# Two-layer conditioned token mixer with gated low-rank expert adapters

A Trainium2 kernel in raw Bass, and a series of changes to it. Each change is traced through the code, then its result is given.

The kernel takes 16 tiles of 128 rows in `G` = 4 groups of `TG` = 4, and overlaps layer 0 of group `i` with layer 1 of group `i - 1` in `phase1(i, ...)` and `phase2(i, ...)`. A prologue computes conditioned mixing weights into `mixT`, and the first `phase1` also prepares transposed weights through the `late` list, dealt out over the four tiles as `shares`. The PE writes the eight banks of `ps`. ACT makes most of the rounded high parts and DVE subtracts to get the low parts, Pool adds the bias terms to x in `xb`, and the sync queue loads and stores tiles. Every cross-engine order comes from hand-written semaphores, and those of the repeated phases have counts that grow with the group and tile index.

## The inputs

The reference program's inputs, by name, type and shape:

~~~text
x: float32 [64, 32, 512]
cond_128: float32 [64, 128]
fside_S_0: float32 [32]
L0_cond_W0: float32 [128, 128]
L0_cond_b0: float32 [128]
L0_cond_W1: float32 [128, 128]
L0_cond_b1: float32 [128]
L0_cond_W2: float32 [128, 8]
L0_cond_b2: float32 [8]
L0_cond_weight: float32 [8, 32, 32, 1]
L0_cond_bias_k: float32 [8, 32]
L0_ffn_gate_w: float32 [8, 512]
L0_ffn_base_w: float32 [512, 512]
L0_ffn_base_b: float32 [512]
L0_ffn_lora_A: float32 [8, 16, 512]
L0_ffn_lora_B: float32 [8, 512, 16]
L1_cond_weight: float32 [32, 8, 9]
L1_cond_c_weight: float32 [32, 128]
L1_ffn_router_w: float32 [4, 512]
L1_ffn_A: float32 [4, 16, 512]
L1_ffn_B: float32 [4, 512, 16]
~~~

## The kernel

This version passes the check below. Parts that the changes do not touch are left out, as marked.

~~~python
from contextlib import ExitStack
import concourse.bass as bass
from concourse import mybir
F32 = mybir.dt.float32
F32R = mybir.dt.float32r
ALU = mybir.AluOpType
ACT = mybir.ActivationFunctionType
AX_X = mybir.AxisListType.X
def two_layer_mixer(nc: bass.Bass, x, cond, fside, W0, b0, W1, b1, W2, b2, mix_w, mix_b,
                    gate_w, base_w, base_b, lora_A, lora_B, conv_w, ctx_w, router_w, A1, B1, out):
    P = 128
    NB, C, D = x.shape
    TT = NB * C // P
    BT = P // C
    TG = 4
    G = TT // TG
    DC = D // P
    CD = cond.shape[1]
    K0 = W2.shape[1]
    E0, R, _ = lora_A.shape
    ER0 = E0 * R
    LG = ER0 + E0
    E1 = router_w.shape[0]
    ER1 = E1 * R
    PJ = ER1 + E1
    CI, TAPS = conv_w.shape[1:]
    PAD = TAPS // 2
    TA = 5
    TB = TAPS - TA
# ... lines 30 to 34 left out
    with ExitStack() as ctx:
        def sb(name, shape, dt=F32):
            return ctx.enter_context(nc.sbuf_tensor(name, shape, dt))
        def sem(name):
            return ctx.enter_context(nc.semaphore(name))
# ... lines 40 to 117 left out
        def gate_tiles(n, e):
            return dict(top=sb(f"top{n}", [P, TG]), above=sb(f"above{n}", [P, TG, e, 2, e]),
                        eq=sb(f"eq{n}", [P, TG, e, e]), rank=sb(f"rank{n}", [P, TG, e]),
                        dif=sb(f"dif{n}", [P, TG, e]), ex=sb(f"ex{n}", [P, TG, e]),
                        kept=sb(f"kept{n}", [P, TG, e]), tot=sb(f"tot{n}", [P, TG]),
                        inv=sb(f"inv{n}", [P, TG]), w=sb(f"w{n}", [P, TG, e]))
        gate0 = gate_tiles(0, E0)
        gate1 = gate_tiles(1, E1)
        ps = ctx.enter_context(nc.psum_tensor("ps", [P, 8, 512], F32))
        TP0, TP1, ZA, ZB, PR, Y = 0, 1, 2, 3, 4, 5
        MISC = 3
# ... lines 129 to 169 left out
        def base_unit(c):
            return dict(need=[(in_base, 16)], n=D, hi=base_h[:, c, :], lo=base_l[:, c, :],
                        moves=[(o * P, base_s[:, o, c * P:(c + 1) * P]) for o in range(DC)])
        def ctxw_unit():
            return dict(need=[(in_ctx, 16)], moves=[(0, ctxw_s[:, :])], full=ctxwT[:, :], n=P)
        def lb_unit():
            return dict(need=[(inner_ok, 1)], n=D, hi=lb_h[:, :], lo=lb_l[:, :], spread=DC,
                        moves=[(o * P, lb_s[:, o, :, :].rearrange("p e r -> p (e r)")) for o in range(DC)])
# ... lines 178 to 183 left out
        def tap_unit(k0, k1):
            return dict(need=[(tap_ok, TAPS)], n=(k1 - k0) * P,
                        hi=tap_h[:, k0:k1, :].rearrange("p k e -> p (k e)"),
                        lo=tap_l[:, k0:k1, :].rearrange("p k e -> p (k e)"),
                        moves=[((k - k0) * P, tapm[:, k, :]) for k in range(k0, k1)])
        def b1e_unit():
            return dict(need=[(inner_ok, 3)], n=D, hi=b1e_h[:, :], lo=b1e_l[:, :], spread=DC,
                        moves=[(o * P, b1e_s[:, o, :, :, :].rearrange("p a e r -> p (a e r)"))
                               for o in range(DC)])
# ... lines 193 to 197 left out
        units += [tap_unit(k, k + 3) for k in range(0, TAPS, 3)] + [b1e_unit()]
        N1 = len(units)
        PREP_BANKS = (TP1, ZA, Y, Y + 1, Y + 2)
        for n, u in enumerate(units):
            u["bank"] = PREP_BANKS[(n - N1 + 2) % len(PREP_BANKS)]
            before = [m for m in range(n) if units[m]["bank"] == u["bank"]]
            u["after"] = before[-1] + 1 if before else 0
            u["his"] = sum("hi" in v for v in units[:n + 1])
            u["src"] = ps[:, u["bank"], 0:u["n"]]
            if "spread" in u:
                u["src"] = u["src"].rearrange("p (o q) -> p q o", o=u["spread"])
                u["hi"], u["lo"] = (v.rearrange("p (q o) -> p q o", o=u["spread"]) for v in (u["hi"], u["lo"]))
        NBASE, NCTX, NPJ = DC, DC + 1, DC + 2 + 2 * DC
        late = list(range(N1))
        late.append("pj_sum")
        late.insert(late.index(NCTX) + 2, "ctx")
        late.insert(late.index(NBASE) + 1, "base_sum")
        shares = [late[len(late) * t // TG:len(late) * (t + 1) // TG] for t in range(TG)]
        def copy_mix_blocks(copy, quads, tiles):
            for q in quads:
                for j in range(BT):
                    src = ps[q * C:(q + 1) * C, PR, :].rearrange("p (m n) -> p m n", n=NB)[:, :, j:NB:BT][:, :, tiles]
                    last = copy(mixT[j * C:(j + 1) * C, tiles, j * C + q:(j + 1) * C:BT], src.rearrange("p m n -> p n m"))
            return last
        def mw_half(where, half, a):
            rows = slice(half * ER1, (half + 1) * ER1)
            if where is ps:
                return ps[rows, TP1, 0:TG // 2 * P].rearrange("p (q n) -> p q n", n=P)
            return mwT[rows, :].rearrange("p (q a n) -> p q a n", a=2, n=P)[:, :, a, :]
        block = ctx.enter_context(nc.Block())
        @block.sync
        def _(sp):
            def load_x(g, t):
                sp.dma_start(xr[:, t, :], x_h[g, t]).then_inc(x_in[t], 16)
            def refill(g):
                for t in range(TG):
                    sp.wait_ge(c0_mm, TG * (g - 1) + t + 1)
                    sp.wait_ge(xb_ok, TG * (g - 1) + t + 1)
                    load_x(g, t)
            def store(g):
                for t in range(TG):
                    sp.wait_ge(out_ok, TG * (g + 1) + t + 1)
                    sp.dma_start(out_h[g, t], outb[:, t, :]).then_inc(out_done[t], 16)
            sp.dma_start(cond_s[:, :], cond).then_inc(in_cond, 16)
            sp.dma_start(w0_s[:, :], W0).then_inc(in_w0, 16)
            sp.dma_start(b0_s[:, :], b0.rearrange("(p a) -> p a", a=1)).then_inc(in_b0, 16)
            sp.dma_start(mixw_s[:, :], mix_w.rearrange("k o i a -> k (o i a)")).then_inc(in_mixw, 16)
            sp.dma_start(w1_s[:, :], W1).then_inc(in_w1, 16)
            sp.dma_start(b1_s[:, :], b1.rearrange("(p a) -> p a", a=1)).then_inc(in_b1, 16)
            sp.dma_start(w2_s[:, :], W2).then_inc(in_w2, 16)
            sp.dma_start(b2_s[:, :], b2.rearrange("(a k) -> a k", a=1)).then_inc(in_b2, 16)
            sp.dma_start(la_s[:, :], lora_A.rearrange("e r d -> (e r) d")).then_inc(in_lg, 16)
            sp.dma_start(gw_s[:, :], gate_w).then_inc(in_lg, 16)
            load_x(0, 0)
            sp.dma_start(mixb_s[:, :, :], mix_b.unsqueeze(1).to_broadcast([K0, BT, C])).then_inc(in_mixb, 16)
            sp.dma_start(base_s[:, :, :], base_w.rearrange("(o p) d -> p o d", p=P)).then_inc(in_base, 16)
            load_x(0, 1)
            sp.dma_start(ctxw_s[:, :], ctx_w.partition_broadcast(BT)).then_inc(in_ctx, 16)
            load_x(0, 2)
            sp.dma_start(lb_in, lora_B.rearrange("e (p o) r -> p e (o r)", p=P)).then_inc(in_lb, 16)
            load_x(0, 3)
            sp.dma_start(a1_s[0:ER1, PAD:PAD + D], A1.rearrange("e r d -> (e r) d")).then_inc(in_a1, 16)
            sp.dma_start(a1_s[ER1:PJ, PAD:PAD + D], router_w).then_inc(in_a1, 16)
            sp.dma_start(conv_s[:, :, :], conv_w.partition_broadcast(BT)).then_inc(in_conv, 16)
            sp.dma_start(fside_s[:, :], fside.rearrange("(p a) -> p a", a=1).partition_broadcast(BT)).then_inc(in_fside, 16)
            sp.dma_start(b1e_in, B1.rearrange("e (p o) r -> p e (o r)", p=P)).then_inc(in_b1e, 16)
            for t in range(TG):
                sp.sem_inc(out_done[t], 16)
            refill(1)
            with nc.sync.Fori(1, G - 1) as i:
                refill(i + 1)
                store(i - 1)
            store(G - 2)
            store(G - 1)
            for t in range(TG):
                sp.wait_ge(out_done[t], 16 * (G + 1))
        @block.gpsimd
        def _(pool):
            nc.gpsimd.memset(warm[:, :], 0.0).then_inc(warm_ok, 1)
            nc.gpsimd.memset(ident[:, :], 0.0).then_inc(const_step, 1)
            pool.wait_ge(const_step, 1)
            nc.gpsimd.affine_select(out=ident[:, :], in_=ident[:, :], compare_op=ALU.not_equal, fill=1.0,
                                    base=0, pattern=[[-1, P]], channel_multiplier=1).then_inc(consts, 1)
            nc.gpsimd.memset(ones[:, :], 1.0).then_inc(consts, 1)
            nc.gpsimd.memset(mixw3.bitcast(F32), 0.0).then_inc(mixw3_zero, 1)
            nc.gpsimd.memset(att3[:, :, :], 0.0).then_inc(att3_zero, 1)
            nc.gpsimd.memset(mixT[:, :, :], 0.0).then_inc(mix_zero, 1)
            nc.gpsimd.memset(ones_r[:, :].bitcast(F32), 1.0).then_inc(consts, 1)
            nc.gpsimd.memset(lower[:, :, :], 1.0).then_inc(const_step, 1)
            pool.wait_ge(const_step, 2)
            nc.gpsimd.affine_select(out=lower[:, :, :], in_=lower[:, :, :], compare_op=ALU.is_gt, fill=0.0,
                                    base=0, pattern=[[1, E0], [-1, E0]], channel_multiplier=0).then_inc(consts, 1)
            nc.gpsimd.memset(a1_s[:, 0:PAD], 0.0)
            nc.gpsimd.memset(a1_s[:, PAD + D:D + 2 * PAD], 0.0).then_inc(pad_ok, 1)
            nc.gpsimd.memset(same_group[:, :], 1.0).then_inc(const_step, 1)
            pool.wait_ge(const_step, 3)
            nc.gpsimd.affine_select(out=same_group[:, :], in_=same_group[:, :], compare_op=ALU.is_ge, fill=0.0,
                                    base=0, pattern=[[-CI, P // CI]], channel_multiplier=1).then_inc(const_step, 1)
            pool.wait_ge(const_step, 4)
            nc.gpsimd.affine_select(out=same_group[:, :], in_=same_group[:, :], compare_op=ALU.is_ge, fill=0.0,
                                    base=CI - 1, pattern=[[CI, P // CI]], channel_multiplier=-1).then_inc(const_step, 1)
            pool.dma_start(baseb_s[:, :], base_b.partition_broadcast(P)).then_inc(in_baseb, 16)
            pool.wait_ge(in_lb, 16)
            nc.gpsimd.tensor_copy(lb_s[:, :, :, :], lb_in.rearrange("p e (o r) -> p o e r", r=R)).then_inc(inner_ok, 1)
            pool.wait_ge(const_step, 5)
            pool.wait_ge(in_conv, 16)
# ... lines 304 to 309 left out
            for n in range(2):
                nc.gpsimd.tensor_copy(b1e_s[:, :, n, :, :],
                                      b1e_in.rearrange("p e (o r) -> p o e r", r=R)).then_inc(inner_ok, 1)
            def bias_x(i, t, l1):
                pool.wait_ge(x_in[t], 16 * (i + 1))
                if l1:
                    pool.wait_ge(x1_ok, TG * (i - 1) + t + 1)
                nc.gpsimd.tensor_tensor(xb[:, t, :], xr[:, t, :], baseb_s[:, :], ALU.add).then_inc(xb_step, 1)
                pool.wait_ge(bias_ok, TG * i + t + 1)
                pool.wait_ge(xb_step, TG * i + t + 1)
                nc.gpsimd.tensor_tensor(xb[:, t, :], xb[:, t, :], xb_b[:, :], ALU.add).then_inc(xb_ok, 1)
            def context(p, after):
                if after:
                    pool.wait_ge(pj_ok, p)
                nc.gpsimd.tensor_tensor(pj_ctx[:, :, :], pj_sum[:, :].unsqueeze(1).to_broadcast([P, TG, PJ]),
                                        ctxbias[:, bass.ds(TG * p, TG)].unsqueeze(2).to_broadcast([P, TG, PJ]),
                                        ALU.mult).then_inc(pj_ctx_ok, 1)
            pool.wait_ge(in_baseb, 16)
            for t in range(TG):
                bias_x(0, t, False)
            pool.wait_ge(sum_ok, 3)
            pool.wait_ge(ctx_ok, 1)
            context(0, False)
# ... lines 333 to 337 left out
        def _(act):
            def prep(n):
                u = units[n]
                if "hi" in u:
                    act.wait_ge(prep_mm, n + 1)
                    nc.scalar.activation(u["hi"], u["src"], ACT.Copy).then_inc(prep_hi, 1)
            act.wait_ge(warm_ok, 1)
            nc.scalar.activation(warm[:, :], warm[:, :], ACT.Gelu)
            act.wait_ge(in_b0, 16)
            act.wait_ge(h1_mm, 1)
            nc.scalar.activation(h1T[:, :], ps[:, MISC, 0:NB], ACT.Gelu, bias=b0_s[:, :]).then_inc(h1_ok, 1)
            act.wait_ge(in_b1, 16)
            act.wait_ge(h2_mm, 1)
            nc.scalar.activation(h2T[:, :], ps[:, MISC, 0:NB], ACT.Gelu, bias=b1_s[:, :]).then_inc(h2_ok, 1)
            act.wait_ge(att_max, 1)
            nc.scalar.activation(att_e[:, :], ps[0:NB, Y, 0:K0], ACT.Exp, bias=att_m[:, :],
                                 accum_out=att_s[:, :]).then_inc(att_exp, 1)
            for n, u in enumerate(lg_units):
                act.wait_ge(lgT_mm, n + 1)
                nc.scalar.activation(u["full"], u["src"], ACT.Copy).then_inc(lg_ok, 1)
            act.wait_ge(mixw_mm, 1)
            act.wait_ge(mix_zero, 1)
            for tiles in (slice(0, TG), slice(TG, TT)):
                copy_mix_blocks(nc.scalar.copy, (0, 1), tiles).then_inc(mixw_a, 1)
            act.wait_ge(sum_mm, 1)
            nc.scalar.activation(lg_sum[:, :], ps[:, MISC, 0:LG], ACT.Copy).then_inc(sum_ok, 1)
            def late_step(n):
                if n == "base_sum":
                    act.wait_ge(sum_mm, 2)
                    nc.scalar.activation(base_sum[:, :], ps[:, MISC, 0:D], ACT.Copy).then_inc(sum_ok, 1)
                elif n == "pj_sum":
                    act.wait_ge(sum_mm, 3)
                    nc.scalar.activation(pj_sum[:, :], ps[:, MISC, 0:PJ], ACT.Copy).then_inc(sum_ok, 1)
                elif n != "ctx":
                    prep(n)
            def bias_term(i, t, first):
                if not first:
                    act.wait_ge(xb_ok, TG * i + t)
                nc.scalar.activation(xb_b[:, :], base_sum[:, :], ACT.Copy,
                                     scale=mixbias[:, bass.ds(TG * i + t, 1)]).then_inc(bias_ok, 1)
            def keep_x1(i, t):
                act.wait_ge(out_ok, TG * (i - 1) + t + 1)
                act.wait_ge(x1_ok, TG * (i - 1) + t + 1)
                nc.scalar.activation(x1p[:, t, :], x1[:, t, :], ACT.Copy).then_inc(x1p_ok, 1)
            def phase1(i, l0, l1, shares=None):
                p = i - 1
                for t in range(TG):
                    if l0:
                        act.wait_ge(c0_mm, TG * i + t + 1)
                        nc.scalar.activation(c0f[:, t, :], ps[:, TP0, :], ACT.Copy).then_inc(c0_full, 1)
                    for n in (shares[t] if shares else ()):
                        late_step(n)
                    if l1:
                        if t + 1 < TG:
                            act.wait_ge(x1T_mm, TG * p + t + 2)
                            nc.scalar.activation(x1Th[:, (t + 1) % 2, :], ps[:, TP1, :], ACT.Copy).then_inc(x1T_hi, 1)
                        act.wait_ge(za_mm, TG * p + t + 1)
                        nc.scalar.activation(zh[:, t, 0:TA, :].rearrange("p k e -> p (k e)"),
                                             ps[:, ZA, 0:TA * PJ], ACT.Copy).then_inc(za_hi, 1)
                        act.wait_ge(zb_mm, TG * p + t + 1)
                        nc.scalar.activation(zh[:, t, TA:TAPS, :].rearrange("p k e -> p (k e)"),
                                             ps[:, ZB, 0:TB * PJ], ACT.Copy).then_inc(zb_hi, 1)
                        keep_x1(i, t)
                        if l0:
                            bias_term(i, t, False)
                    if shares and t:
                        act.wait_ge(mixb_ok, 1)
                        bias_term(0, t - 1, t == 1)
            def phase2(i, l0, l1):
                if l0:
                    act.wait_ge(dif0_ok, i + 1)
                    nc.scalar.activation(gate0["ex"][:, :, :], gate0["dif"][:, :, :], ACT.Exp).then_inc(ex0_ok, 1)
                if not l1:
                    bias_term(0, TG - 1, False)
                if l1:
                    act.wait_ge(dif1_ok, i)
                    nc.scalar.activation(gate1["ex"][:, :, :], gate1["dif"][:, :, :], ACT.Exp).then_inc(ex1_ok, 1)
                if l0:
                    act.wait_ge(lwT_mm, i + 1)
                    nc.scalar.activation(lwTh[:, :], ps[:, TP0, :], ACT.Copy).then_inc(lwT_hi, 1)
                if l1:
                    act.wait_ge(mwT_mm, i)
                    for a in range(2):
                        nc.scalar.activation(mw_half(mwT, 0, a), mw_half(ps, a, a), ACT.Copy).then_inc(mwT_hi, 1)
                if l0:
                    act.wait_ge(x1T_mm, TG * i + 1)
                    nc.scalar.activation(x1Th[:, 0, :], ps[:, TP1, :], ACT.Copy).then_inc(x1T_hi, 1)
            phase1(0, True, False, shares)
            phase2(0, True, False)
            with nc.scalar.Fori(1, G) as i:
                phase1(i, True, True)
# ... lines 429 to 432 left out
        def _(dve):
            def prep(n):
                u = units[n]
                if "hi" in u:
                    dve.wait_ge(prep_hi, u["his"])
                    nc.vector.tensor_tensor(u["lo"], u["src"], u["hi"].bitcast(F32), ALU.subtract).then_inc(prep_ok, 1)
                else:
                    dve.wait_ge(prep_mm, n + 1)
                    nc.vector.tensor_copy(u["full"], u["src"]).then_inc(prep_ok, 1)
            dve.wait_ge(condT_mm, 1)
            nc.vector.tensor_copy(condT[:, :], ps[:, MISC, 0:NB]).then_inc(condT_ok, 1)
            dve.wait_ge(in_mixw, 16)
            dve.wait_ge(mixw3_zero, 1)
            for n in range(2):
                nc.vector.tensor_copy(mixw3[32 * n:32 * n + K0, :], mixw_s).then_inc(mixw3_hi, 1)
            dve.wait_ge(mixw3_hi, 1)
            nc.vector.tensor_tensor(mixw3[64:64 + K0, :], mixw_s, mixw3[0:K0, :].bitcast(F32),
                                    ALU.subtract).then_inc(mixw3_ok, 1)
            dve.wait_ge(att_mm, 1)
            nc.vector.reduce_max(att_m[:, :], ps[0:NB, Y, 0:K0], AX_X, negate=True).then_inc(att_max, 1)
            dve.wait_ge(att_exp, 1)
            nc.vector.reciprocal(att_r[:, :], att_s[:, :]).then_inc(att_inv, 1)
            dve.wait_ge(att_inv, 1)
            dve.wait_ge(att3_zero, 1)
            nc.vector.tensor_scalar(att3[:, :, 0:K0], att_e[:, :].unsqueeze(1).to_broadcast([NB, 3, K0]),
                                    att_r[:, 0:1], None, ALU.mult).then_inc(att_ok, 1)
            dve.wait_ge(attT_mm, 1)
            nc.vector.tensor_copy(att3T[0:64 + K0, :], ps[0:64 + K0, MISC, 0:NB]).then_inc(att3_hi, 1)
            dve.wait_ge(att3_hi, 1)
            nc.vector.tensor_tensor(att3T[32:32 + K0, :], ps[32:32 + K0, MISC, 0:NB],
                                    att3T[32:32 + K0, :].bitcast(F32), ALU.subtract).then_inc(att3_ok, 1)
            nc.vector.tensor_copy(attT[:, :], ps[0:K0, MISC, 0:NB]).then_inc(attT_ok, 1)
            dve.wait_ge(mixw_mm, 1)
            dve.wait_ge(mix_zero, 1)
            for tiles in (slice(0, TG), slice(TG, TT)):
                copy_mix_blocks(nc.vector.tensor_copy, (2, 3), tiles).then_inc(mixw_v, 1)
            dve.wait_ge(mixb_mm, 1)
            for j in range(BT):
                last = nc.vector.tensor_copy(mixbias[j * C:(j + 1) * C, :], ps[j * C:(j + 1) * C, Y + 1, j:NB:BT])
            last.then_inc(mixb_ok, 1)
            dve.wait_ge(consts, 4)
            dve.wait_ge(mixb_ok, 1)
            dve.wait_ge(sum_ok, 1)
            def gates(i, g, logits, e, scale, step_sem, dif_ok, ex_ok, n0, out_w):
                count = [0]
                def step(ins):
                    count[0] += 1
                    ins.then_inc(step_sem, 1)
                    dve.wait_ge(step_sem, n0 + count[0])
# ... lines 482 to 487 left out
                nc.vector.tensor_tensor(g["dif"][:, :, :], logits,
                                        g["top"][:, :].unsqueeze(2).to_broadcast([P, TG, e]),
                                        ALU.subtract).then_inc(dif_ok, 1)
                low = lower[:, 0:e, 0:e].unsqueeze(1).to_broadcast([P, TG, e, e])
                step(nc.vector.tensor_tensor(above[:, :, :, 1, :], g["eq"][:, :, :, :], low, ALU.mult))
# ... lines 493 to 502 left out
            GATE_STEPS = 7
            def minus_hi(lo, bank, hi):
                return nc.vector.tensor_tensor(lo, bank, hi.bitcast(F32), ALU.subtract)
            def late_step(n):
                if n == "ctx":
                    dve.wait_ge(ctx_mm, 1)
                    dve.wait_ge(in_fside, 16)
                    for j in range(BT):
                        rows = slice(j * C, (j + 1) * C)
                        last = nc.vector.tensor_scalar(ctxbias[rows, :], ps[rows, MISC, j:NB:BT],
                                                       fside_s[rows, 0:1], None, ALU.add)
                    last.then_inc(ctx_ok, 1)
                elif n not in ("base_sum", "pj_sum"):
                    prep(n)
            def phase1(i, l0, l1, shares=None):
                p = i - 1
                for t in range(TG):
                    if l0:
                        dve.wait_ge(c0_full, TG * i + t + 1)
                        nc.vector.tensor_copy(c0h[:, t, :], c0f[:, t, :]).then_inc(c0_hi, 1)
                        dve.wait_ge(c0_hi, TG * i + t + 1)
                        minus_hi(c0l[:, t, :], c0f[:, t, :], c0h[:, t, :]).then_inc(c0_lo, 1)
                    for n in (shares[t] if shares else ()):
                        late_step(n)
                    if l1:
                        if t + 1 < TG:
                            dve.wait_ge(x1T_hi, TG * p + t + 2)
                            minus_hi(x1Tl[:, (t + 1) % 2, :], ps[:, TP1, :], x1Th[:, (t + 1) % 2, :]).then_inc(x1T_lo, 1)
                        dve.wait_ge(za_hi, TG * p + t + 1)
                        minus_hi(zl[:, t, 0:TA, :].rearrange("p k e -> p (k e)"), ps[:, ZA, 0:TA * PJ],
                                 zh[:, t, 0:TA, :].rearrange("p k e -> p (k e)")).then_inc(za_lo, 1)
                        dve.wait_ge(zb_hi, TG * p + t + 1)
                        minus_hi(zl[:, t, TA:TAPS, :].rearrange("p k e -> p (k e)"), ps[:, ZB, 0:TB * PJ],
                                 zh[:, t, TA:TAPS, :].rearrange("p k e -> p (k e)")).then_inc(zb_lo, 1)
                    if l0:
                        dve.wait_ge(lg_mm, TG * i + t + 1)
                        nc.vector.scalar_tensor_tensor(out=lgs[:, t, :], in0=lg_sum[:, :],
                                                       scalar=mixbias[:, bass.ds(TG * i + t, 1)],
                                                       in1=ps[:, PR, 0:LG], op0=ALU.mult, op1=ALU.add).then_inc(lg_out, 1)
            def phase2(i, l0, l1):
                p = i - 1
                if l0:
                    dve.wait_ge(lg_out, TG * (i + 1))
                    gates(i + 1, gate0, lgs[:, :, ER0:LG], E0, SCALE0, gate0_step, dif0_ok, ex0_ok,
                          GATE_STEPS * i, None)
                    nc.vector.tensor_tensor(lw[:, :, :].rearrange("p t (e r) -> p t e r", r=R),
                                            lgs[:, :, 0:ER0].rearrange("p t (e r) -> p t e r", r=R),
                                            gate0["w"][:, :, :].unsqueeze(3).to_broadcast([P, TG, E0, R]),
                                            ALU.mult).then_inc(lw_ok, 1)
                if l1:
                    dve.wait_ge(pj_mm, i)
                    dve.wait_ge(pj_ctx_ok, i)
                    nc.vector.tensor_tensor(pj[:, :, :], ps[:, PR, 0:TG * PJ].rearrange("p (t e) -> p t e", e=PJ),
                                            pj_ctx[:, :, :], ALU.add).then_inc(pj_ok, 1)
                    dve.wait_ge(pj_ok, i)
                    gates(i, gate1, pj[:, :, ER1:PJ], E1, SCALE1, gate1_step, dif1_ok, ex1_ok,
                          GATE_STEPS * p, None)
                    nc.vector.tensor_tensor(mw[:, :, :].rearrange("p t (e r) -> p t e r", r=R),
                                            pj[:, :, 0:ER1].rearrange("p t (e r) -> p t e r", r=R),
                                            gate1["w"][:, :, :].unsqueeze(3).to_broadcast([P, TG, E1, R]),
                                            ALU.mult).then_inc(mw_ok, 1)
                if l0:
                    dve.wait_ge(lwT_hi, i + 1)
                    minus_hi(lwTl[:, :], ps[:, TP0, :], lwTh[:, :]).then_inc(lwT_lo, 1)
                def make_x1(t):
                    dve.wait_ge(y_mm, TG * i + t + 1)
                    dve.wait_ge(xb_ok, TG * i + t + 1)
                    if l1:
                        dve.wait_ge(x1p_ok, TG * p + t + 1)
                    nc.vector.tensor_tensor(x1[:, t, :], ps[:, y_bank[t], :], xb[:, t, :], ALU.add).then_inc(x1_ok, 1)
                def make_out(t):
                    dve.wait_ge(d_mm, TG * p + t + 1)
                    dve.wait_ge(x1p_ok, TG * p + t + 1)
                    dve.wait_ge(out_done[t], 16 * i)
                    nc.vector.tensor_tensor(outb[:, t, :], ps[:, ZA + t % 2, :], x1p[:, t, :], ALU.add).then_inc(out_ok, 1)
                if l0:
                    for t in range(TG - 1):
                        make_x1(t)
                if l1:
                    for a in range(2):
                        dve.wait_ge(mwT_hi, 2 * p + a + 1)
                        minus_hi(mw_half(mwT, 1, a), mw_half(ps, a, a), mw_half(mwT, 0, a)).then_inc(mwT_lo, 1)
                    make_out(0)
                    make_out(1)
                if l0:
                    dve.wait_ge(x1T_hi, TG * i + 1)
                    minus_hi(x1Tl[:, 0, :], ps[:, TP1, :], x1Th[:, 0, :]).then_inc(x1T_lo, 1)
                if l0:
                    make_x1(TG - 1)
                if l1:
                    make_out(2)
                    make_out(3)
            dve.sem_inc(out_ok, TG)
            phase1(0, True, False, shares)
            phase2(0, True, False)
            with nc.vector.Fori(1, G) as i:
                phase1(i, True, True)
                phase2(i, True, True)
            phase1(G, False, True)
            phase2(G, False, True)
        @block.tensor
        def _(pe):
            KB = (4, 1, 2, 2, 3)
            def prep(n):
                u = units[n]
                for s, v in u["need"]:
                    pe.wait_ge(s, v)
                if u["after"]:
                    pe.wait_ge(prep_ok, u["after"])
                elif u["bank"] == Y + 1:
                    pe.wait_ge(mixb_ok, 1)
                transposes(u).then_inc(prep_mm, 1)
            def transposes(u):
                for col, src in u["moves"]:
                    rows, cols = src.shape
                    last = nc.tensor.transpose(ps[0:cols, u["bank"], col:col + rows], src, ident[0:rows, 0:rows])
                return last
            def keep_busy(n):
                for _ in range(n):
                    nc.tensor.matmul(ps[:, Y + 2, 0:P], ident[:, :], ident[:, :], start=True, stop=True)
            pe.wait_ge(consts, 1)
            keep_busy(KB[0])
            pe.wait_ge(in_cond, 16)
            nc.tensor.transpose(ps[:, MISC, 0:NB], cond_s[:, :], ident[0:NB, 0:NB]).then_inc(condT_mm, 1)
            keep_busy(KB[1])
            pe.wait_ge(in_w0, 16)
            pe.wait_ge(condT_ok, 1)
            nc.tensor.matmul(ps[:, MISC, 0:NB], w0_s[:, :], condT[:, :], start=True, stop=True).then_inc(h1_mm, 1)
            keep_busy(KB[2])
            pe.wait_ge(in_w1, 16)
            pe.wait_ge(h1_ok, 1)
            nc.tensor.matmul(ps[:, MISC, 0:NB], w1_s[:, :], h1T[:, :], start=True, stop=True).then_inc(h2_mm, 1)
            keep_busy(KB[3])
            pe.wait_ge(consts, 2)
            pe.wait_ge(in_b2, 16)
            nc.tensor.matmul(ps[0:NB, Y, 0:K0], ones[0:1, 0:NB], b2_s[:, :], start=True, stop=False)
            pe.wait_ge(in_w2, 16)
            pe.wait_ge(h2_ok, 1)
            nc.tensor.matmul(ps[0:NB, Y, 0:K0], h2T[:, :], w2_s[:, :], start=False, stop=True).then_inc(att_mm, 1)
            keep_busy(KB[4])
            pe.wait_ge(att_ok, 1)
            nc.tensor.transpose(ps[0:96, MISC, 0:NB], att3[:, :, :].rearrange("b n k -> b (n k)"),
                                ident[0:NB, 0:NB]).then_inc(attT_mm, 1)
            pe.wait_ge(in_lg, 32)
            for u in lg_units:
                transposes(u).then_inc(lgT_mm, 1)
            pe.wait_ge(mixw3_ok, 1)
            pe.wait_ge(mixw3_hi, 2)
            pe.wait_ge(att3_ok, 1)
            for m in range(C * C // P):
                last = nc.tensor.matmul(ps[:, PR, m * NB:(m + 1) * NB], mixw3[0:64 + K0, m * P:(m + 1) * P],
                                        att3T[0:64 + K0, :], start=True, stop=True)
            last.then_inc(mixw_mm, 1)
            pe.wait_ge(in_mixb, 16)
            pe.wait_ge(attT_ok, 1)
            nc.tensor.matmul(ps[:, Y + 1, 0:NB], mixb_s[:, :, :].rearrange("k j o -> k (j o)"), attT[:, :],
                             start=True, stop=True).then_inc(mixb_mm, 1)
            pe.wait_ge(lg_ok, 2)
            for c in range(DC):
                last = nc.tensor.matmul(ps[:, MISC, 0:LG], ones[:, :], lgT[:, c, :], start=c == 0, stop=c == DC - 1)
            last.then_inc(sum_mm, 1)
            pe.wait_ge(mixw_a, 1)
            pe.wait_ge(mixw_v, 1)
            def hi_lo(dst, stationary, moving, start=True, stop=True):
                n = len(stationary)
                for c in range(n):
                    (sh, sl), (mh, ml) = stationary[c], moving[c]
                    nc.tensor.matmul(dst, sh, mh, start=start and c == 0, stop=False)
                    end = stop and c == n - 1
                    last = nc.tensor.matmul(dst, sh, ml, start=False, stop=end and sl is None)
                    if sl is not None:
                        last = nc.tensor.matmul(dst, sl, mh, start=False, stop=end)
                return last
            def transpose_x1(t):
                for c in range(DC):
                    last = nc.tensor.transpose(ps[:, TP1, c * P:(c + 1) * P], x1[:, t, c * P:(c + 1) * P], ident[:, :])
                last.then_inc(x1T_mm, 1)
# ... lines 680 to 686 left out
            def base(t):
                cols = [slice(c * P, (c + 1) * P) for c in range(DC)]
                hi_lo(ps[:, y_bank[t], :], [(c0h[:, t, c], c0l[:, t, c]) for c in cols],
                      [(base_h[:, c, :], base_l[:, c, :]) for c in range(DC)], stop=False)
            def experts0(t):
                cols = slice(t * P, (t + 1) * P)
                hi_lo(ps[:, y_bank[t], :], [(lwTh[:, cols], lwTl[:, cols])], [(lb_h[:, :], lb_l[:, :])],
                      start=False).then_inc(y_mm, 1)
            def experts1(t):
                cols = slice(t * P, (t + 1) * P)
                nc.tensor.matmul(ps[:, ZA + t % 2, :], mwT[:, cols], b1e_h[:, :], start=True, stop=False)
                nc.tensor.matmul(ps[:, ZA + t % 2, :], mwT[:, cols], b1e_l[:, :], start=False,
                                 stop=True).then_inc(d_mm, 1)
            def late_step(n):
                if n == "base_sum":
                    pe.wait_ge(consts, 3)
                    pe.wait_ge(prep_ok, NBASE)
                    pe.wait_ge(sum_ok, 1)
                    hi_lo(ps[:, MISC, 0:D], [(ones_r[:, :], None)] * DC,
                          [(base_h[:, c, :], base_l[:, c, :]) for c in range(DC)]).then_inc(sum_mm, 1)
                elif n == "ctx":
                    pe.wait_ge(prep_ok, NCTX)
                    pe.wait_ge(sum_ok, 2)
                    nc.tensor.matmul(ps[:, MISC, 0:NB], ctxwT[:, :], condT[:, :], start=True, stop=True).then_inc(ctx_mm, 1)
                elif n == "pj_sum":
                    pe.wait_ge(prep_ok, NPJ)
                    pe.wait_ge(ctx_ok, 1)
                    hi_lo(ps[:, MISC, 0:PJ], [(ones_r[:, :], None)] * DC,
                          [(pj_h[:, c, PAD, :], pj_l[:, c, PAD, :]) for c in range(DC)]).then_inc(sum_mm, 1)
                else:
                    prep(n)
            def phase1(i, l0, l1, shares=None):
                p = i - 1
                for t in range(TG):
                    if l0:
                        pe.wait_ge(x_in[t], 16 * (i + 1))
                        if t:
                            pe.wait_ge(c0_full, TG * i + t)
                        for c in range(DC):
                            last = nc.tensor.matmul(ps[:, TP0, c * P:(c + 1) * P], xr[:, t, c * P:(c + 1) * P],
                                                    mixT[:, bass.ds(TG * i + t, 1), :].rearrange("p a o -> p (a o)"),
                                                    start=True, stop=True)
                        last.then_inc(c0_mm, 1)
                    for n in (shares[t] if shares else ()):
                        late_step(n)
                    if l1:
                        pe.wait_ge(x1T_lo, TG * p + t + 1)
                        if t + 1 < TG:
                            transpose_x1(t + 1)
                        if t:
                            pe.wait_ge(za_lo, TG * p + t)
                        else:
                            pe.wait_ge(out_ok, TG * p + 3)
                        project_x1(t, ZA, 0, TA).then_inc(za_mm, 1)
                        if t:
                            pe.wait_ge(zb_lo, TG * p + t)
                        else:
                            pe.wait_ge(out_ok, TG * p + 4)
                        project_x1(t, ZB, TA, TAPS).then_inc(zb_mm, 1)
                    if l0:
                        pe.wait_ge(c0_full, TG * i + t + 1)
                        if t:
                            pe.wait_ge(lg_out, TG * i + t)
                        elif shares:
                            pe.wait_ge(mixw_a, 2)
                            pe.wait_ge(mixw_v, 2)
                        for c in range(DC):
                            last = nc.tensor.matmul(ps[:, PR, 0:LG], c0f[:, t, c * P:(c + 1) * P], lgT[:, c, :],
                                                    start=c == 0, stop=c == DC - 1)
                        last.then_inc(lg_mm, 1)
            def phase2(i, l0, l1):
                p = i - 1
                if l0:
                    pe.wait_ge(c0_lo, TG * i + 1)
                    base(0)
                if l1:
                    pe.wait_ge(zb_lo, TG * i)
                    if l0:
                        pe.wait_ge(lg_out, TG * (i + 1))
                    hi_lo(ps[:, PR, 0:TG * PJ], [(tap_h[:, k, :], tap_l[:, k, :]) for k in range(TAPS)],
                          [(zh[:, :, k, :], zl[:, :, k, :]) for k in range(TAPS)]).then_inc(pj_mm, 1)
                if l0:
                    pe.wait_ge(c0_lo, TG * i + 2)
                    base(1)
                    pe.wait_ge(lw_ok, i + 1)
                    for t in range(TG):
                        last = nc.tensor.transpose(ps[:, TP0, t * P:(t + 1) * P], lw[:, t, :], ident[:, :])
                    last.then_inc(lwT_mm, 1)
                    pe.wait_ge(c0_lo, TG * i + 3)
                    base(2)
                    pe.wait_ge(lwT_lo, i + 1)
                    for t in range(TG - 1):
                        experts0(t)
                if l1:
                    pe.wait_ge(mw_ok, i)
                    for q in range(TG // 2):
                        last = nc.tensor.transpose(ps[:, TP1, q * P:(q + 1) * P],
                                                   mw[:, 2 * q:2 * q + 2, :].rearrange("p a e -> p (a e)"), ident[:, :])
                    last.then_inc(mwT_mm, 1)
                if l0:
                    pe.wait_ge(c0_lo, TG * i + 4)
                    pe.wait_ge(x1_ok, TG * i + 1)
                    base(3)
                if l1:
                    for t in range(2):
                        pe.wait_ge(mwT_lo, 2 * p + t + 1)
                        experts1(t)
                if l0:
                    transpose_x1(0)
                    experts0(3)
                if l1:
                    for t in (2, 3):
                        pe.wait_ge(out_ok, TG * i + t - 1)
                        experts1(t)
            phase1(0, True, False, shares)
            pe.wait_ge(prep_ok, N1 - 2)
            phase2(0, True, False)
            pe.wait_ge(prep_ok, N1)
            with nc.tensor.Fori(1, G) as i:
                phase1(i, True, True)
                phase2(i, True, True)
            phase1(G, False, True)
            phase2(G, False, True)
_INS = ["x", "cond_128", "fside_S_0", "L0_cond_W0", "L0_cond_b0", "L0_cond_W1", "L0_cond_b1", "L0_cond_W2",
        "L0_cond_b2", "L0_cond_weight", "L0_cond_bias_k", "L0_ffn_gate_w", "L0_ffn_base_w", "L0_ffn_base_b",
        "L0_ffn_lora_A", "L0_ffn_lora_B", "L1_cond_weight", "L1_cond_c_weight", "L1_ffn_router_w",
        "L1_ffn_A", "L1_ffn_B"]
_OUTS = [((64, 32, 512), "float32")]
def kernel(**inputs):
# ... lines 816 to 818 left out
    from concourse.bass_utils import run_bass_kernel_spmd as _run
    nc = _bacc.Bacc("TRN2", target_bir_lowering=False, num_devices=1)
    arrays, args = {}, []
    for name in _INS:
        a = _np.ascontiguousarray(inputs[name])
        arrays[f"in_{name}_dram"] = a
        args.append(nc.dram_tensor(f"in_{name}_dram", a.shape, _mybir.dt.from_np(a.dtype), kind="ExternalInput").ap())
    for i, (shape, dtype) in enumerate(_OUTS):
        dt = _mybir.dt.from_np(_np.dtype(dtype))
        args.append(nc.dram_tensor(f"out_{i}_dram", shape, dt, kind="ExternalOutput").ap())
# ... lines 829 to 832 left out
~~~

## The check

Each version is built for the chip and then run in the instruction-level simulator with its race detector on. The run must end, and the outputs must be finite and agree with the reference within bounds. A version can fail by a data race (a PSUM bank conflict among them), a semaphore race, a deadlock, NaN or inf, wrong values, a read of memory that it has not written, or a refusal by the build. The simulator fills memory that was never written with NaN and refuses most reads of bytes that still belong to an earlier tile.

## Change 1, to the kernel above

~~~diff
--- before.py
+++ after.py
@@ -279,10 +279,10 @@
             nc.gpsimd.affine_select(out=ident[:, :], in_=ident[:, :], compare_op=ALU.not_equal, fill=1.0,
                                     base=0, pattern=[[-1, P]], channel_multiplier=1).then_inc(consts, 1)
             nc.gpsimd.memset(ones[:, :], 1.0).then_inc(consts, 1)
+            nc.gpsimd.memset(ones_r[:, :].bitcast(F32), 1.0).then_inc(consts, 1)
             nc.gpsimd.memset(mixw3.bitcast(F32), 0.0).then_inc(mixw3_zero, 1)
             nc.gpsimd.memset(att3[:, :, :], 0.0).then_inc(att3_zero, 1)
             nc.gpsimd.memset(mixT[:, :, :], 0.0).then_inc(mix_zero, 1)
-            nc.gpsimd.memset(ones_r[:, :].bitcast(F32), 1.0).then_inc(consts, 1)
             nc.gpsimd.memset(lower[:, :, :], 1.0).then_inc(const_step, 1)
             pool.wait_ge(const_step, 2)
             nc.gpsimd.affine_select(out=lower[:, :, :], in_=lower[:, :, :], compare_op=ALU.is_gt, fill=0.0,
@@ -602,7 +602,7 @@
             phase2(G, False, True)
         @block.tensor
         def _(pe):
-            KB = (4, 1, 2, 2, 3)
+            KB = (7,2,3,4,8,3,2)
             def prep(n):
                 u = units[n]
                 for s, v in u["need"]:
@@ -619,8 +619,8 @@
                 return last
             def keep_busy(n):
                 for _ in range(n):
-                    nc.tensor.matmul(ps[:, Y + 2, 0:P], ident[:, :], ident[:, :], start=True, stop=True)
-            pe.wait_ge(consts, 1)
+                    nc.tensor.matmul(ps[:, Y + 2, 0:2 * P], ones_r[:, :], ones_r[:, :].unsqueeze(1).to_broadcast([P, 2, P]), start=True, stop=True)
+            pe.wait_ge(consts, 3)
             keep_busy(KB[0])
             pe.wait_ge(in_cond, 16)
             nc.tensor.transpose(ps[:, MISC, 0:NB], cond_s[:, :], ident[0:NB, 0:NB]).then_inc(condT_mm, 1)
@@ -646,6 +646,7 @@
             pe.wait_ge(in_lg, 32)
             for u in lg_units:
                 transposes(u).then_inc(lgT_mm, 1)
+            keep_busy(KB[5])
             pe.wait_ge(mixw3_ok, 1)
             pe.wait_ge(mixw3_hi, 2)
             pe.wait_ge(att3_ok, 1)
@@ -653,6 +654,7 @@
                 last = nc.tensor.matmul(ps[:, PR, m * NB:(m + 1) * NB], mixw3[0:64 + K0, m * P:(m + 1) * P],
                                         att3T[0:64 + K0, :], start=True, stop=True)
             last.then_inc(mixw_mm, 1)
+            keep_busy(KB[6])
             pe.wait_ge(in_mixb, 16)
             pe.wait_ge(attT_ok, 1)
             nc.tensor.matmul(ps[:, Y + 1, 0:NB], mixb_s[:, :, :].rearrange("k j o -> k (j o)"), attT[:, :],
@@ -747,13 +749,12 @@
                         pe.wait_ge(c0_full, TG * i + t + 1)
                         if t:
                             pe.wait_ge(lg_out, TG * i + t)
-                        elif shares:
-                            pe.wait_ge(mixw_a, 2)
-                            pe.wait_ge(mixw_v, 2)
                         for c in range(DC):
                             last = nc.tensor.matmul(ps[:, PR, 0:LG], c0f[:, t, c * P:(c + 1) * P], lgT[:, c, :],
                                                     start=c == 0, stop=c == DC - 1)
                         last.then_inc(lg_mm, 1)
+                if shares:
+                    pe.wait_ge(prep_ok, N1)
             def phase2(i, l0, l1):
                 p = i - 1
                 if l0:
@@ -799,9 +800,7 @@
                         pe.wait_ge(out_ok, TG * i + t - 1)
                         experts1(t)
             phase1(0, True, False, shares)
-            pe.wait_ge(prep_ok, N1 - 2)
             phase2(0, True, False)
-            pe.wait_ge(prep_ok, N1)
             with nc.tensor.Fori(1, G) as i:
                 phase1(i, True, True)
                 phase2(i, True, True)
~~~

The change moves the `ones_r` memset earlier, bases larger and more numerous `keep_busy` matmuls on it, drops the `mixw_a` and `mixw_v` waits before the first `lg_mm` group, and puts one `prep_ok` wait at the end of the first `phase1`. Two things are to be checked: whether every copy out of bank `PR` into `mixT` precedes that group, and whether `prep_ok` reaches `N1` without any `phase2` work.

ACT empties quads 0 and 1 of bank `PR` in two `copy_mix_blocks` calls, then runs the `lg_sum` copy and the 512-column `c0f` copy whose `c0_full` the PE awaits ahead of `lg_mm`. The Trainium skill's PSUM page calls the ScalarE and VectorE queues strict FIFO, so ACT's copies come before that signal. DVE empties quads 2 and 3, then makes four `mixbias` copies, the last raising `mixb_ok`. `NPJ` is 14, and at least two tap units and `b1e_unit` follow, so `late` has at least 20 entries and `shares[0]` holds units 0 to 4. These take five different banks with `u["after"]` at 0; one meets `elif u["bank"] == Y + 1` and waits for `mixb_ok`, above `lg_mm`.

`shares` covers all of `late`, so DVE's first `phase1` raises `prep_ok` once for each of the `N1` units. They need `prep_mm`, sent inside the PE loop above the new wait, and `prep_hi` from ACT's `phase1`. ACT's `bias_term` calls there await `xb_ok` at 1 and 2, which Pool gives from `bias_ok` 1 and 2. No `phase2` signal enters, so the count reaches `N1`. The `ones_r` memset is now the third `consts` increment, which `pe.wait_ge(consts, 3)` awaits before `keep_busy`.

Verdict: it passes the check.

Result: the version passed the check.

## Change 2, to the kernel above

~~~diff
--- before.py
+++ after.py
@@ -209,10 +209,10 @@
                 u["hi"], u["lo"] = (v.rearrange("p (q o) -> p q o", o=u["spread"]) for v in (u["hi"], u["lo"]))
         NBASE, NCTX, NPJ = DC, DC + 1, DC + 2 + 2 * DC
         late = list(range(N1))
-        late.append("pj_sum")
-        late.insert(late.index(NCTX) + 2, "ctx")
-        late.insert(late.index(NBASE) + 1, "base_sum")
+        late.insert(late.index(NCTX) + 5, "ctx")
+        late.insert(late.index(NBASE) + 4, "base_sum")
         shares = [late[len(late) * t // TG:len(late) * (t + 1) // TG] for t in range(TG)]
+        assert "base_sum" in shares[1]
         def copy_mix_blocks(copy, quads, tiles):
             for q in quads:
                 for j in range(BT):
@@ -279,10 +279,10 @@
             nc.gpsimd.affine_select(out=ident[:, :], in_=ident[:, :], compare_op=ALU.not_equal, fill=1.0,
                                     base=0, pattern=[[-1, P]], channel_multiplier=1).then_inc(consts, 1)
             nc.gpsimd.memset(ones[:, :], 1.0).then_inc(consts, 1)
+            nc.gpsimd.memset(ones_r[:, :].bitcast(F32), 1.0).then_inc(consts, 1)
             nc.gpsimd.memset(mixw3.bitcast(F32), 0.0).then_inc(mixw3_zero, 1)
             nc.gpsimd.memset(att3[:, :, :], 0.0).then_inc(att3_zero, 1)
             nc.gpsimd.memset(mixT[:, :, :], 0.0).then_inc(mix_zero, 1)
-            nc.gpsimd.memset(ones_r[:, :].bitcast(F32), 1.0).then_inc(consts, 1)
             nc.gpsimd.memset(lower[:, :, :], 1.0).then_inc(const_step, 1)
             pool.wait_ge(const_step, 2)
             nc.gpsimd.affine_select(out=lower[:, :, :], in_=lower[:, :, :], compare_op=ALU.is_gt, fill=0.0,
@@ -402,6 +402,7 @@
                             bias_term(i, t, False)
                     if shares and t:
                         act.wait_ge(mixb_ok, 1)
+                        act.wait_ge(sum_ok, 2)
                         bias_term(0, t - 1, t == 1)
             def phase2(i, l0, l1):
                 if l0:
@@ -409,6 +410,7 @@
                     nc.scalar.activation(gate0["ex"][:, :, :], gate0["dif"][:, :, :], ACT.Exp).then_inc(ex0_ok, 1)
                 if not l1:
                     bias_term(0, TG - 1, False)
+                    late_step("pj_sum")
                 if l1:
                     act.wait_ge(dif1_ok, i)
                     nc.scalar.activation(gate1["ex"][:, :, :], gate1["dif"][:, :, :], ACT.Exp).then_inc(ex1_ok, 1)
@@ -602,7 +604,7 @@
             phase2(G, False, True)
         @block.tensor
         def _(pe):
-            KB = (4, 1, 2, 2, 3)
+            KB = (7,2,4,4,8,3,2)
             def prep(n):
                 u = units[n]
                 for s, v in u["need"]:
@@ -619,8 +621,8 @@
                 return last
             def keep_busy(n):
                 for _ in range(n):
-                    nc.tensor.matmul(ps[:, Y + 2, 0:P], ident[:, :], ident[:, :], start=True, stop=True)
-            pe.wait_ge(consts, 1)
+                    nc.tensor.matmul(ps[:, Y + 2, 0:2 * P], ones_r[:, :], ones_r[:, :].unsqueeze(1).to_broadcast([P, 2, P]), start=True, stop=True)
+            pe.wait_ge(consts, 3)
             keep_busy(KB[0])
             pe.wait_ge(in_cond, 16)
             nc.tensor.transpose(ps[:, MISC, 0:NB], cond_s[:, :], ident[0:NB, 0:NB]).then_inc(condT_mm, 1)
@@ -646,6 +648,7 @@
             pe.wait_ge(in_lg, 32)
             for u in lg_units:
                 transposes(u).then_inc(lgT_mm, 1)
+            keep_busy(KB[5])
             pe.wait_ge(mixw3_ok, 1)
             pe.wait_ge(mixw3_hi, 2)
             pe.wait_ge(att3_ok, 1)
@@ -653,6 +656,7 @@
                 last = nc.tensor.matmul(ps[:, PR, m * NB:(m + 1) * NB], mixw3[0:64 + K0, m * P:(m + 1) * P],
                                         att3T[0:64 + K0, :], start=True, stop=True)
             last.then_inc(mixw_mm, 1)
+            keep_busy(KB[6])
             pe.wait_ge(in_mixb, 16)
             pe.wait_ge(attT_ok, 1)
             nc.tensor.matmul(ps[:, Y + 1, 0:NB], mixb_s[:, :, :].rearrange("k j o -> k (j o)"), attT[:, :],
@@ -768,6 +772,8 @@
                 if l0:
                     pe.wait_ge(c0_lo, TG * i + 2)
                     base(1)
+                    if not l1:
+                        late_step("pj_sum")
                     pe.wait_ge(lw_ok, i + 1)
                     for t in range(TG):
                         last = nc.tensor.transpose(ps[:, TP0, t * P:(t + 1) * P], lw[:, t, :], ident[:, :])
@@ -802,6 +808,7 @@
             pe.wait_ge(prep_ok, N1 - 2)
             phase2(0, True, False)
             pe.wait_ge(prep_ok, N1)
+            pe.wait_ge(sum_ok, 3)
             with nc.tensor.Fori(1, G) as i:
                 phase1(i, True, True)
                 phase2(i, True, True)
~~~

The change moves the `ones_r` memset earlier, enlarges and extends the `keep_busy` matmuls, shifts `base_sum` and `ctx` later in `late`, and moves `pj_sum` into the first `phase2`. Two things are to be checked: whether `base_sum` is complete before the first `bias_term` reads it, and whether each use of bank `MISC`, `pj_sum` included, is read out before the next write to that bank.

`late.insert(late.index(NBASE) + 4, "base_sum")` gives index 8, and the `assert` holds it in `shares[1]`. ACT copies `base_sum` among the late steps of t = 1 and then meets `act.wait_ge(sum_ok, 2)` ahead of `bias_term(0, 0, True)`. `lg_sum` gives `sum_ok` 1, the `base_sum` copy gives 2, and `pj_sum` comes only in `phase2`. A count of 2 therefore means the copy is complete. The PE sends its `sum_mm` in the same share, with no wait on a `bias_term`.

Bank `MISC` is read out link by link. `base_sum` awaits `sum_ok` 1, from the copy of the `LG` sums. `ctx`, at index 11, awaits `sum_ok` 2. `pj_sum` awaits `ctx_ok`, raised once DVE has filled `ctxbias`. ACT reaches its `pj_sum` copy after `bias_term(0, TG - 1, False)`, whose `xb_ok` of 3 rests on three earlier `bias_ok`. The PE issues the matmuls ahead of its `lw_ok` wait, so neither blocks the other. `ZB` is the same bank 3, and `project_x1(t, ZB, TA, TAPS)` first runs behind `pe.wait_ge(sum_ok, 3)`.

Verdict: it passes the check.

Result: the version passed the check.

## Change 3, on top of change 2

~~~diff
--- before.py
+++ after.py
@@ -656,7 +656,6 @@
                 last = nc.tensor.matmul(ps[:, PR, m * NB:(m + 1) * NB], mixw3[0:64 + K0, m * P:(m + 1) * P],
                                         att3T[0:64 + K0, :], start=True, stop=True)
             last.then_inc(mixw_mm, 1)
-            keep_busy(KB[6])
             pe.wait_ge(in_mixb, 16)
             pe.wait_ge(attT_ok, 1)
             nc.tensor.matmul(ps[:, Y + 1, 0:NB], mixb_s[:, :, :].rearrange("k j o -> k (j o)"), attT[:, :],
@@ -751,9 +750,6 @@
                         pe.wait_ge(c0_full, TG * i + t + 1)
                         if t:
                             pe.wait_ge(lg_out, TG * i + t)
-                        elif shares:
-                            pe.wait_ge(mixw_a, 2)
-                            pe.wait_ge(mixw_v, 2)
                         for c in range(DC):
                             last = nc.tensor.matmul(ps[:, PR, 0:LG], c0f[:, t, c * P:(c + 1) * P], lgT[:, c, :],
                                                     start=c == 0, stop=c == DC - 1)
~~~

The change removes the `keep_busy(KB[6])` call after `mixw_mm` and the tensor engine's waits for `mixw_a` and `mixw_v` to reach 2 before the first `lg_mm` group. Two things are to be checked: whether the ACT and DVE copies out of bank `PR` are finished before that group writes it, and whether the `mixT` tiles from `TG` on are complete before a later `phase1` reads them.

ACT copies quads 0 and 1 out of `PR` in two calls, then runs `lg_sum` and the 512-column `c0f` copy; the PE awaits `c0_full` at 1 before the first `lg_mm` group. The Trainium skill's PSUM page states that ScalarE and VectorE queues are strict FIFO, so ACT's copies come before that signal. DVE copies quads 2 and 3, then makes four `mixbias` copies, the last with `mixb_ok`. The unit on bank `Y + 1` awaits `mixb_ok`. Its number among the first five is `(N1 + 1) % 5`. The `assert` puts index 8 below half of `late`, so `N1` is at least 16. For 16, 17 and 18 that unit is 2, 3 and 4, while `shares[0]` holds 4, 4 and 5 units; a larger `N1` keeps at least five. The PE thus waits for DVE before `lg_mm`.

The `mixT` tiles from `TG` on are filled by the second call on each engine, which `c0_full` and `mixb_ok` also follow. The PE has seen both in `phase1(0, ...)`, before any later group reads them. The removed `keep_busy(KB[6])` signals nothing.

Verdict: it passes the check.

Result: the version passed the check.
